# A change to a kernel

A Trainium2 kernel in raw Bass. Each change is traced through the code before it is run; then its result is given, and at the end why.

## The inputs

From the reference program:

~~~python
kernel_name = 'mk_conv_preact_d2_conv_nchw96_d9cb63'
~~~

The reference program's inputs, by name, type and shape:

~~~text
x: float32 [4, 96, 48, 48]
L0_conv_w1: float32 [192, 96]
L0_conv_b1: float32 [192]
L0_conv_w2: float32 [96, 192]
L0_conv_b2: float32 [96]
L0_conv_ln_w: float32 [96]
L0_conv_ln_b: float32 [96]
L1_conv_in_proj_w: float32 [384, 96]
L1_conv_conv_w: float32 [192, 1, 3, 3]
L1_conv_conv_b: float32 [192]
L1_conv_x_proj_w: float32 [4, 38, 192]
L1_conv_dt_proj_w: float32 [4, 192, 6]
L1_conv_dt_proj_b: float32 [4, 192]
L1_conv_A_log: float32 [4, 192, 16]
L1_conv_Ds: float32 [4, 192]
L1_conv_ln_g: float32 [192]
L1_conv_ln_b: float32 [192]
L1_conv_c1_w: float32 [384, 192, 1, 1]
L1_conv_c1_b: float32 [384]
L1_conv_bn1_g: float32 [384]
L1_conv_bn1_b: float32 [384]
L1_conv_bn1_m: float32 [384]
L1_conv_bn1_v: float32 [384]
L1_conv_c2_w: float32 [384, 1, 3, 3]
L1_conv_c2_b: float32 [384]
L1_conv_bn2_g: float32 [384]
L1_conv_bn2_b: float32 [384]
L1_conv_bn2_m: float32 [384]
L1_conv_bn2_v: float32 [384]
L1_conv_c3_w: float32 [96, 384, 1, 1]
L1_conv_c3_b: float32 [96]
L1_conv_se1_w: float32 [48, 96]
L1_conv_se1_b: float32 [48]
L1_conv_se2_w: float32 [96, 48]
L1_conv_se2_b: float32 [96]
~~~

## The kernel

This version passes the check below. Parts that the changes do not touch are left out, as marked.

~~~python
from contextlib import ExitStack
import concourse.bass as bass
from concourse import mybir
BATCH, C, H, W = 4, 96, 48, 48
L = H * W
E = 192
NSTATE = 16
RANK = 6
HALF_WIN = 6
ROWS = 8
CH = ROWS * W
NCH = L // CH
TQ_Y, TQ_X = 8, 16
KEY_Y, KEY_X = TQ_Y + 2 * HALF_WIN, TQ_X + 2 * HALF_WIN
KEYS = KEY_Y * KEY_X
KC = 4 * KEY_X
# ... lines 17 to 19 left out
PADW = W + 2
PADN = PADW * PADW
QS = 6
PC = L // 3
# ... lines 24 to 26 left out
RING = 12
# ... lines 28 to 31 left out
Y_BANK, V_BANK, C_BANK = 0, (2, 4), 6
# ... lines 33 to 37 left out
CUB_SCALE = 3 ** -0.5
LOG_MARGIN = 6e-8
NEG = -1e30
XR = 2 * RANK
def key_origin(i, j):
# ... lines 43 to 49 stand in the diff
        ("lng", 2), ("lnb", 2), ("c1b", 3), ("bn1g", 3), ("bn1b", 3), ("bn1m", 3), ("bn1v", 3),
        ("c2w", 27), ("c2b", 3), ("bn2g", 3), ("bn2b", 3), ("bn2m", 3), ("bn2v", 3),
        ("c3b", 1), ("se1b", 1), ("se2b", 1)]
BACK = [("c1a", 2 * E), ("c1bm", 2 * E), ("c3", 3 * C), ("se1", E // 4), ("se2", E // 2)]
def columns(table):
    at, out = 0, {}
# ... lines 56 to 59 left out
PCOL, PWIDTH = columns(PACK)
BCOL, BWIDTH = columns(BACK)
XPM, XPD = 128, 32 + XR
# ... lines 63 to 65 left out
        self.sem = ctx.enter_context(nc.semaphore(name))
        self.per = per
    def at(self, b, k=None):
        return b * self.per + (self.per if k is None else k)
def build(nc, x, pack, back, xpw, masks, maskq, sels, out):
    f32, bf16 = mybir.dt.float32, mybir.dt.bfloat16
    ALU, ACT, AX = mybir.AluOpType, mybir.ActivationFunctionType, mybir.AxisListType
    with ExitStack() as ctx:
        def sb(name, shape, dt=f32):
            return ctx.enter_context(nc.sbuf_tensor(name, shape, dt))
        def sig(name, per=1):
            return Signal(ctx, nc, name, per)
        PK = sb("packed_weights", [128, PWIDTH])
# ... lines 79 to 81 left out
        MQ = sb("window_query_rows", [24, 128], bf16)
        X1 = sb("x_after_layer0", [C, L])
        XS = [sb(f"scan_input_{g}", [128, L]) for g in range(3)]
        PBC = sb("b_c_split_rows", [96, 4, L], bf16)
        RD = sb("dt_and_c_rows", [128, L])
        U = sb("work", [128, 2 * RING * PC + 8 * PC + L])
        BK = sb("back_weights", [128, BWIDTH])
        SM = sb("small", [128, 128])
        CARRY = SM[:, 0:NSTATE]
        NA = sb("neg_a", [128, QS * NSTATE])
        PS = ctx.enter_context(nc.psum_tensor("psum", [128, 8, 512], f32))
        def w(name, rows=128, lo=0, n=None):
            at, width = PCOL[name]
            return PK[0:rows, at + lo:at + lo + (width - lo if n is None else n)]
        def wb(name, rows=128, lo=0, n=None):
            at, width = BCOL[name]
            return BK[0:rows, at + lo:at + lo + (width - lo if n is None else n)]
        def u(at, width=L, rows=128):
            return U[0:rows, at:at + width]
        def two_banks(bank):
            return PS[:, bank:bank + 2, :].rearrange("p a n -> p (a n)")[:, 0:PC]
# ... lines 103 to 108 left out
        def piece_at(r):
            q, i = divmod(r, 3)
            return (2 - i if q % 2 else i) * PC
        def chunked(ap):
            return ap.rearrange("p (a b) -> p a b", b=CH)
        def image(ap):
            return ap.rearrange("p (h w) -> p h w", w=W)
        def half(h):
            return slice(h * L // 2, (h + 1) * L // 2)
        def ps3(rows, h, lo=0):
            return PS[lo:lo + rows, 3 * h:3 * h + 3, 0:CH]
        def image_t(ap):
            return ap.rearrange("p (w h) -> p h w", h=H)
        def ps6(rows, lo=0):
            return PS[lo:lo + rows, 0:NCH, 0:CH]
        def ps_rows(rows, lo=0):
# ... lines 125 to 128 left out
        def one(name, rows=C, at=0):
            return w(name, rows, at, 1)
        def small(k, rows=C, n=1):
            return SM[0:rows, k:k + n]
        BN_STATS = 0
        MV, VC, DM, MG, STD, RSTD = 36, 38, 39, 40, 42, 44
        T_M8, T_NM, T_E8, T_Z, T_RZ = 46, 62, 64, 80, 116
        S1, B1C, S2, B2C, DSUM = 84, 87, 90, 93, 96
        TSUM, TMEAN, SE1, SE2, LNC = 98, 99, 100, 101, 102
        CT = 104
        EPS5, ONE, CUBB, CUBC, LEAST = 120, 121, 122, 123, 124
        XG, XN, XL, SQ, NR, DD = (k * L for k in range(6))
        HID = [3 * L, 4 * L]
        at = 6 * L
# ... lines 143 to 148 left out
        def tb(name, t, rows=128):
# ... lines 150 to 160 left out
        G = [k * PC for k in range(RING)]
        A = [(RING + k) * PC for k in range(RING)]
        top = 2 * RING * PC
        DL = [top, top + PC]
        CS = [top + 2 * PC, top + 3 * PC]
        UX = [top + 4 * PC, top + 5 * PC]
        TW, TL = top + 6 * PC, top + 7 * PC
        YS = top + 8 * PC
        XP = YS
# ... lines 170 to 180 stand in the diff
        x_in, mask_in, xpw_in, stored = (sig(n) for n in ("x_in", "masks_in", "xpw_in", "stored"))
        gn_stat, gn_mv, gn_mean, gn_mg, gn_dev, gn_vc, gn_var, gn_std, gn_rstd, xg_ready = (
            sig(n, p) for n, p in (("gn_stats", 2 * NCH), ("gn_channel", 2), ("gn_mean", 2), ("gn_mean_sb", 2),
                                   ("gn_dev", 2), ("gn_second", 2), ("gn_var", 2), ("gn_std", 2),
                                   ("gn_rstd", 2), ("gn_out", 2)))
        sq_ready, ssq_ready, nrm_ln, nrm_inv, xn_ready = (sig(n) for n in (
            "squares", "norm2_psum", "norm_ln", "norm_inv", "unit_vectors"))
        mu_ready, dev_ready, dsq_ready, lvar_ready, lvar_ln, linv, lnorm = (sig(n) for n in (
            "ln0_mean", "ln0_dev", "ln0_dev2", "ln0_var", "ln0_var_ln", "ln0_inv", "ln0_scaled"))
        q_ready, k_ready, s_ready, kt_psum, kt_sb, m8_ready, rest_ready, nm_ready, z_ready, exp_ready, exp2_ready, \
            wts_ready, rz_ready, wt_psum, wt_sb, agg_psum, agg_sb, turned_psum, enh_ready = (
                sig(n, TILES) for n in ("queries_copied", "keys_copied", "sims_psum", "keysT_psum", "keysT_sb",
# ... lines 193 to 203 left out
        pbc_in = sig("split_rows_placed", 12 * 16)
        dt_psum, dt_sb, sp_abs, sp_exp, sp_square, sp_ln, sp_quad, sp_cubic, sp_log1p, dlt_ready, cs_ready, \
            ux_ready = (sig(n, p) for n, p in (
# ... lines 207 to 210 left out
        a_ready, g_ready, gu_ready, b_full, v_ready, scanned, y_added = (
            sig(n, PIECES) for n in ("decay", "guard", "guard_dlt_x", "b_in_psum", "scan_term", "scanned", "y_added"))
        carried = sig("state_saved", QS * 2 * NSTATE)
        c_full = sig("c_in_psum", RUNS * len(BY_DVE))
        ch_dve, ch_pool = sig("c_h_vector", RUNS * len(BY_DVE)), sig("c_h_gpsimd", RUNS * len(BY_POOL))
# ... lines 216 to 226 stand in the diff
        ftap, btap = sig("conv_taps", 8), sig("conv2_taps", 16)
        fconv, bconv = sig("conv_sum", 1), sig("conv2_sum", 2)
        tmean, se1_psum, se1_ready, se2_psum, se2_ready, se_plus, out_ready = (sig(n) for n in (
            "t_mean", "se1_psum", "se1_out", "se2_psum", "se2_out", "se_factor", "out_ready"))
        settled = {e.engine: sig(f"settled_{k}") for k, e in
                   enumerate((nc.sync, nc.gpsimd, nc.scalar, nc.vector))}
        setup_v, setup_a = sig("setup_vector"), sig("setup_scalar")
# ... lines 234 to 245 left out
        def saved(b, t):
            q, rest = divmod(t, 3 * NSTATE)
            return carried.sem, carried.at(b, q * 2 * NSTATE + rest + 1)
# ... lines 249 to 252 left out
        def alone(eng, *waits):
            for signal, count in waits:
                eng.wait_ge(signal.sem, count)
            eng.sem_inc(settled[eng.engine].sem, 1)
        block = ctx.enter_context(nc.Block())
        @block.sync
        def _(sp):
            sp.dma_start(PK[:, :], pack).then_inc(loaded.sem, 16)
            sp.dma_start(SEL[:, :], sels).then_inc(loaded.sem, 16)
            sp.dma_start(MQ[:, :], maskq).then_inc(loaded.sem, 16)
            sp.dma_start(BK[:, :], back).then_inc(loaded.sem, 16)
            with sp.Fori(0, BATCH) as b:
                alone(sp, (x_free, x_free.at(b)))
                sp.dma_start(X0, x[bass.ds(b * C, C), :]).then_inc(x_in.sem, 16)
                sp.dma_start(MK, masks).then_inc(mask_in.sem, 16)
                sp.wait_ge(x1_ready.sem, x1_ready.at(b))
                sp.dma_start(u(XP, XPW), xpw).then_inc(xpw_in.sem, 16)
# ... lines 270 to 273 left out
                sp.wait_ge(hi_ready.sem, hi_ready.at(b))
                place(0, HI)
                sp.wait_ge(c_rows_ready.sem, c_rows_ready.at(b))
                sp.dma_start(CD[:, :], RD[64:128, :]).then_inc(c_saved.sem, 16)
                sp.wait_ge(mid_ready.sem, mid_ready.at(b))
                place(1, MID)
                sp.wait_ge(lo_ready.sem, lo_ready.at(b))
                place(2, LO)
                sp.wait_ge(c_saved.sem, c_saved.at(b))
                for t in range(PIECES):
# ... lines 284 to 287 left out
                    at = piece_at(r)
                    turn, k = divmod(by_pool(t), CRING)
                    if turn:
                        sp.wait_ge(ch_pool.sem, ch_pool.at(b, by_pool(t) + 1 - CRING))
                    for lo in (0, 64):
# ... lines 293 to 299 stand in the diff
        def _(pool):
            pool.sem_inc(x_free.sem, 1)
            pool.sem_inc(stored.sem, 16)
            pool.sem_inc(ready.sem, 1)
            with pool.Fori(0, BATCH) as b:
                xn_img, xg_img = image(u(XN, L, C)), image(u(XG, L, C))
                def copies(t):
                    i, j = divmod(t, NT_X)
                    ky, kx = key_origin(i, j)
                    alone(pool, *([(kt_psum, kt_psum.at(b, t - 1))] if t >= 2 else []))
# ... lines 310 to 323 left out
                nc.gpsimd.memset(u(PAD[0], 2 * PADN), 0.0).then_inc(pad_zero.sem, 1)
# ... lines 325 to 346 left out
                def after_scan(t):
                    r, n = divmod(t, NSTATE)
                    if n in BY_POOL:
# ... lines 350 to 352 left out
                        nc.gpsimd.tensor_tensor(ring(A, t), ring(G, t), CR[:, k * PC:(k + 1) * PC], ALU.mult)\
                            .then_inc(ch_pool.sem, 1)
                cubic(0)
                dlt_x(0)
                for t in range(PIECES + LEAD):
                    if t < PIECES:
# ... lines 359 to 365 stand in the diff
                alone(pool, (low_zero, low_zero.at(b, 2)))
                nc.gpsimd.memset(u(PAD2[0], 3 * PADN), 0.0).then_inc(pad2_zero.sem, 1)
        @block.scalar
        def _(act):
            f = nc.scalar.activation
            act.wait_ge(loaded.sem, LOADS)
            act.wait_ge(setup_v.sem, 1)
            f(small(CT, 128, 3), w("bn1v"), ACT.Sqrt, bias=small(EPS5, 128)).then_inc(setup_a.sem, 1)
            f(small(CT + 3, 128, 3), w("bn2v"), ACT.Sqrt, bias=small(EPS5, 128)).then_inc(setup_a.sem, 1)
            f(NA[:, :], w("alog"), ACT.Copy, scale=-1.0).then_inc(setup_a.sem, 1)
            act.wait_ge(ready.sem, CONSTS)
            act.wait_ge(setup_a.sem, 3)
            with act.Fori(0, BATCH) as b:
                def group_norm(l):
                    act.wait_ge(gn_var.sem, gn_var.at(b, l + 1))
                    f(small(STD), PS[0:C, 7, 1:2], ACT.Sqrt, bias=small(EPS5)).then_inc(gn_std.sem, 1)
                def inverse_root(dst, src, bias, ln, done):
                    f(chunked(dst), src, ACT.Ln, bias=bias).then_inc(ln.sem, 1)
                    act.wait_ge(ln.sem, ln.at(b))
                    f(dst, dst, ACT.Exp, scale=-0.5).then_inc(done.sem, 1)
                group_norm(0)
                act.wait_ge(xg_ready.sem, xg_ready.at(b, 1))
                f(u(SQ, L, C), u(XG, L, C), ACT.Square).then_inc(sq_ready.sem, 1)
# ... lines 389 to 391 left out
                f(u(SQ, L, C), u(DD, L, C), ACT.Square).then_inc(dsq_ready.sem, 1)
# ... lines 393 to 395 left out
                for t in range(TILES):
# ... lines 397 to 399 left out
                    f(nm, m8[:, 0:1], ACT.Copy, scale=-1.0).then_inc(nm_ready.sem, 1)
# ... lines 401 to 408 left out
                    f(tb("exp", t).rearrange("p (a n) -> p a n", a=2), PS[:, 2 * p:2 * p + 2, 0:KEYS // 2],
                      ACT.Exp, bias=nm).then_inc(exp_ready.sem, 1)
                    if t >= 2:
                        act.wait_ge(wt_psum.sem, wt_psum.at(b, t - 1))
                    f(tb("wts", t), tb("rest", t), ACT.Exp, bias=nm).then_inc(exp2_ready.sem, 1)
# ... lines 414 to 416 left out
                    f(tb("keysT", t, KC), PS[0:KC, 6, 0:NKC * C], ACT.Copy).then_inc(kt_sb.sem, 1)
# ... lines 418 to 438 left out
                f(image_t(XS[2][64:128, :]), image(U[64:128, ACC:ACC + L]), ACT.Silu,
                  bias=PK[64:128, PCOL["convb"][0] + 1:PCOL["convb"][0] + 2]).then_inc(xs_ready.sem, 1)
# ... lines 441 to 474 left out
                def split_mid(h):
                    act.wait_ge(r1_ready.sem, r1_ready.at(b, h + 1))
                    f(MID[:, half(h)], u(R1 + h * L // 2, L // 2), ACT.Copy).then_inc(mid_ready.sem, 1)
                for h in range(2):
                    act.wait_ge(rd_psum.sem, rd_psum.at(b, h + 1))
                    f(chunked(RD[0:XPD, half(h)]), ps3(XPD, h), ACT.Copy).then_inc(rd_ready.sem, 1)
# ... lines 481 to 492 left out
                for r in range(RUNS):
                    act.wait_ge(dlt_ready.sem, dlt_ready.at(b, r + 1))
                    act.wait_ge(cs_ready.sem, cs_ready.at(b, r + 1))
                    def decay(n):
# ... lines 497 to 500 left out
                        f(ring(A, t), u(DL[r % 2], PC), ACT.Exp, scale=NA[:, k:k + 1]).then_inc(a_ready.sem, 1)
                    def guard(n):
                        t = r * NSTATE + n
                        k = r // 3 * NSTATE + n
                        if t >= RING:
                            act.wait_ge(*product(b, t - RING))
                            if carries(t - RING):
                                old = t - RING
                                m = old % NSTATE
                                last = G[old % RING] + (0 if old // NSTATE // 3 % 2 else PC - 1)
                                act.wait_ge(scanned.sem, scanned.at(b, old + 1))
                                f(CARRY[:, m:m + 1], U[:, last:last + 1], ACT.Copy).then_inc(carried.sem, 1)
# ... lines 513 to 516 left out
                    for block_no in range(NSTATE // BLOCK):
                        parts = (guard, decay) if block_no % 2 == 0 else (decay, guard)
                        for part in parts:
# ... lines 520 to 522 left out
                                part(n)
                            if ahead and block_no == 0 and part == decay:
                                if r >= 1:
                                    raw_dt(r + 1)
                                softplus_abs(r + 1)
                            if ahead and block_no == 1 and part == decay:
# ... lines 529 to 546 stand in the diff
                        act.wait_ge(c1_psum.sem, c1_psum.at(b, 2 * k + h + 1))
                        f(interior(u(PAD2[k], PADN))[:, 3 * h:3 * h + 3], ps_rows(128)[:, 3 * h:3 * h + 3],
                          ACT.Relu, bias=small(B1C + k, 128), scale=small(S1 + k, 128)).then_inc(c1_pad.sem, 1)
                for k in range(2):
                    act.wait_ge(bconv.sem, bconv.at(b, k + 1))
                    f(u(MIX[k]), u(MIX[k]), ACT.Relu, bias=small(B2C + k, 128),
                      scale=small(S2 + k, 128)).then_inc(mix_ready.sem, 1)
                for h in range(2):
                    act.wait_ge(c2_psum.sem, c2_psum.at(b, h + 1))
                    f(chunked(u(MIX[2] + h * L // 2, L // 2)), ps3(128, h), ACT.Relu, bias=small(B2C + 2, 128),
                      scale=small(S2 + 2, 128)).then_inc(mix_ready.sem, 1)
# ... lines 558 to 561 left out
                f(small(TMEAN), small(TSUM), ACT.Copy, scale=1.0 / L).then_inc(tmean.sem, 1)
# ... lines 563 to 566 left out
                f(small(SE2), PS[0:C, 7, 3:4], ACT.Sigmoid, bias=one("se2b")).then_inc(se2_ready.sem, 1)
# ... lines 568 to 570 left out
        def _(pe):
            mm = nc.tensor.matmul
            ident = w("ident")
            pe.wait_ge(loaded.sem, LOADS)
            pe.wait_ge(ready.sem, CONSTS)
            def plane(lhs_rhs, rows, done, lo=0, halves=None):
                for c in range(NCH):
                    if halves is not None and c % 3 == 0:
                        if c == 3:
                            last.then_inc(done.sem, 1)
                        if halves:
                            signal, count = halves[c // 3]
                            pe.wait_ge(signal.sem, count)
                    for k, (lhs, rhs) in enumerate(lhs_rhs):
                        last = mm(PS[lo:lo + rows, c, 0:CH], lhs, rhs(c), start=(k == 0),
                                  stop=(k == len(lhs_rhs) - 1))
                last.then_inc(done.sem, 1)
            def cut(ap):
                return lambda c: ap[:, c * CH:(c + 1) * CH]
            def turned(ap):
                v = ap.rearrange("p (w h) -> p h w", h=H)
                return lambda c: v[:, c * ROWS:(c + 1) * ROWS, :]
# ... lines 593 to 597 left out
            with pe.Fori(0, BATCH) as b:
                def group_norm(l):
                    pe.wait_ge(gn_mv.sem, gn_mv.at(b, l + 1))
                    mm(PS[0:C, 7, 0:1], w("gmean", C), small(MV), start=True, stop=True).then_inc(gn_mean.sem, 1)
                    pe.wait_ge(gn_vc.sem, gn_vc.at(b, l + 1))
                    mm(PS[0:C, 7, 1:2], w("gmean", C), small(VC), start=True, stop=True).then_inc(gn_var.sem, 1)
# ... lines 604 to 613 left out
                def sims(t):
# ... lines 615 to 625 left out
                    for hf in range(2):
                        last = mm(PS[:, 2 * (t % 2) + hf, 0:KEYS // 2], MQ[:, :],
# ... lines 628 to 630 left out
                def aggregate(t):
# ... lines 632 to 635 left out
                    for k in range(NKC):
                        last = mm(PS[:, 7, 0:C], tb("wtsT", t, KC)[:, k * 128:(k + 1) * 128],
                                  tb("keysT", t, KC)[:, k * C:(k + 1) * C], start=(k == 0), stop=(k == NKC - 1))
                    last.then_inc(agg_psum.sem, 1)
                def turn_keys(t):
                    if t >= 1:
                        pe.wait_ge(kt_sb.sem, kt_sb.at(b, t))
                    for k in range(NKC):
                        last = nc.tensor.transpose(PS[0:KC, 6, k * C:(k + 1) * C],
                                                   tb("keys", t, C)[:, k * KC:(k + 1) * KC], w("ident", C, 0, C))
                    last.then_inc(kt_psum.sem, 1)
                def turn_weights(t):
# ... lines 648 to 650 left out
                    for k in range(NKC):
                        last = nc.tensor.transpose(PS[0:KC, 4 + k // 4, (k % 4) * 128:(k % 4) * 128 + 128],
# ... lines 653 to 670 left out
                for k in range(2):
                    plane([(w("w1", C, k * C, C), cut(u(XL, L, C)))], C, hid_psum,
                          halves=[(hid_ready, hid_ready.at(b, h + 1)) for h in range(2)] if k else ())
                plane([(w("w2", C, k * C, C), cut(u(HID[k], L, C))) for k in range(2)], C, ffn_psum,
                      halves=[(hid_ready, hid_ready.at(b, h + 3)) for h in range(2)])
# ... lines 676 to 678 left out
                plane([(w("in_b", C), cut(u(FG, L, C)))], 128, xi_psum,
                      halves=[(xi_pad, xi_pad.at(b, h + 1)) for h in range(2)])
# ... lines 681 to 684 left out
                def dt_product(r):
                    g, s = divmod(r // 3, 2)
                    at = piece_at(r)
                    for c0, cw in PC_CUTS:
                        last = mm(PS[:, C_BANK + c0 // 512, 0:cw],
# ... lines 690 to 700 left out
                for c in range(3):
                    last = dt_rows(c, 1)
                last.then_inc(rd_psum.sem, 1)
                for g in (2, 0, 1):
                    for c in range(3, 6):
                        last = dt_rows(c, g)
# ... lines 707 to 709 left out
                for h in range(2):
                    pe.wait_ge(rd_ready.sem, rd_ready.at(b, h + 1))
                    for c in range(3 * h, 3 * h + 3):
                        for g in range(3):
                            last = mm(PS[0:XPM, c, 0:CH], u(XP + g * XPM, XPM), XS[g][:, c * CH:(c + 1) * CH],
                                      start=(g == 0), stop=(g == 2))
                    last.then_inc(xp_psum.sem, 1)
                pe.wait_ge(dt_sb.sem, dt_sb.at(b, 1))
                dt_product(1)
                def broadcast(r, n, which, bank, done):
# ... lines 720 to 726 left out
                    for c0, cw in PC_CUTS:
                        last = mm(PS[:, bank + c0 // 512, 0:cw], spread,
                                  PBC[:, 2 * which + s, at + c0:at + c0 + cw], start=True, stop=True)
                    last.then_inc(done.sem, 1)
# ... lines 731 to 736 left out
                def add_y(t):
                    r, n = divmod(t, NSTATE)
                    pe.wait_ge(*product(b, t))
                    if n == 0 and r >= 1:
                        pe.wait_ge(y_out.sem, y_out.at(b, r))
                    for c0, cw in PC_CUTS:
                        last = mm(PS[:, Y_BANK + c0 // 512, 0:cw], ident,
                                  ring(A, t)[:, c0:c0 + cw], start=(n == 0), stop=(n == NSTATE - 1),
                                  skip_group_check=True)
                    last.then_inc(y_added.sem, 1)
                for t in range(PIECES):
# ... lines 748 to 760 left out
                    if n in BY_DVE:
                        pe.wait_ge(*product(b, t))
                        after = by_dve(t) + 1
                        r1, k1 = divmod(after, len(BY_DVE))
                        if dt_here and n == DT_AT:
                            dt_product(r + 2)
                        elif r1 < RUNS and not (k1 == 0 and in_c_bank(r1 + 1)):
# ... lines 768 to 793 stand in the diff
                plane([(wb("c3", 128, k * C, C), cut(u(MIX[k]))) for k in range(3)], C, c3_psum,
                      halves=[(mix_ready, mix_ready.at(b, h + 3)) for h in range(2)])
                pe.wait_ge(tmean.sem, tmean.at(b))
                mm(PS[0:E // 4, 7, 2:3], wb("se1", C), small(TMEAN), start=True, stop=True)\
                    .then_inc(se1_psum.sem, 1)
                pe.wait_ge(se1_ready.sem, se1_ready.at(b))
                mm(PS[0:C, 7, 3:4], wb("se2", E // 4), small(SE1, E // 4), start=True, stop=True)\
                    .then_inc(se2_psum.sem, 1)
        @block.vector
        def _(dve):
            v = nc.vector
            v.memset(small(EPS5, 128), 1e-5)
# ... lines 806 to 813 left out
            for k, (cb, g, bb, m, sc, off) in enumerate((("c1b", "bn1g", "bn1b", "bn1m", S1, B1C),
# ... lines 815 to 817 left out
                v.tensor_tensor(dif, w(cb), w(m), ALU.subtract).then_inc(setup_v.sem, 1)
                steps += 2
                dve.wait_ge(setup_v.sem, steps)
                v.tensor_tensor(small(sc, 128, 3), w(g), inv, ALU.mult).then_inc(setup_v.sem, 1)
                steps += 1
                dve.wait_ge(setup_v.sem, steps)
                v.tensor_tensor(dif, dif, small(sc, 128, 3), ALU.mult).then_inc(setup_v.sem, 1)
                steps += 1
                dve.wait_ge(setup_v.sem, steps)
                v.tensor_tensor(small(off, 128, 3), dif, w(bb), ALU.add).then_inc(setup_v.sem, 1)
# ... lines 828 to 832 left out
            with dve.Fori(0, BATCH) as b:
                def group_norm(l, src, dst):
                    stats = small(BN_STATS, C, 6 * NCH).rearrange("p (a k) -> p a k", k=6)
                    for c in range(NCH):
                        v.bn_stats(stats[:, c, :], src[:, c * CH:(c + 1) * CH]).then_inc(gn_stat.sem, 1)
# ... lines 838 to 840 left out
                    v.tensor_copy(small(MG + l), PS[0:C, 7, 0:1]).then_inc(gn_mg.sem, 1)
                    dve.wait_ge(gn_mg.sem, gn_mg.at(b, l + 1))
                    v.tensor_tensor(small(DM), small(MV), small(MG + l), ALU.subtract).then_inc(gn_dev.sem, 1)
# ... lines 844 to 866 left out
                for t in range(TILES + 2):
# ... lines 868 to 895 left out
                    if r >= 0:
# ... lines 897 to 899 left out
                        v.scalar_tensor_tensor(out=dst, in0=dst, scalar=one("ln0b"),
                                               in1=PS[0:C, 7, 128:256].rearrange("p (h w) -> p h w", w=TQ_X),
                                               op0=ALU.add, op1=ALU.add).then_inc(enh_ready.sem, 1)
                dve.wait_ge(enh_ready.sem, enh_ready.at(b))
                v.tensor_tensor(X1[:, :], u(XL, L, C), X0, ALU.add).then_inc(x1_part.sem, 1)
                dve.wait_ge(ffn_psum.sem, ffn_psum.at(b))
                dve.wait_ge(x1_part.sem, x1_part.at(b))
                v.scalar_tensor_tensor(out=chunked(X1[:, :]), in0=ps6(C), scalar=one("b2"), in1=chunked(X1[:, :]),
                                       op0=ALU.add, op1=ALU.add).then_inc(x1_ready.sem, 1)
                dve.wait_ge(x1_ready.sem, x1_ready.at(b))
                def diagonals(at, weights, done):
                    v.tensor_tensor(u(at, 9 * 128).rearrange("p (k m) -> p k m", k=9),
                                    w("ident").unsqueeze(1).broadcast_to([128, 9, 128]),
                                    weights.unsqueeze(2).broadcast_to([128, 9, 128]), ALU.mult)\
                        .then_inc(done.sem, 1)
                def depthwise(acc, pad, weights, lo, tap, done):
                    pv = pad.rearrange("p (h w) -> p h w", w=PADW)
                    for k in range(9):
                        src, wk = pv[:, k // 3:k // 3 + H, k % 3:k % 3 + W], weights[:, k:k + 1]
                        if k == 0:
                            v.tensor_scalar(image(acc), src, wk, None, ALU.mult).then_inc(tap.sem, 1)
                        else:
                            dve.wait_ge(tap.sem, tap.at(b, lo + k))
                            v.scalar_tensor_tensor(out=image(acc), in0=src, scalar=wk, in1=image(acc),
                                                   op0=ALU.mult, op1=ALU.add)\
                                .then_inc(tap.sem if k < 8 else done.sem, 1)
# ... lines 926 to 929 left out
                for h in range(2):
                    dve.wait_ge(hi_ready.sem, hi_ready.at(b, h + 1))
                    v.tensor_tensor(chunked(u(R1 + h * L // 2, L // 2)), ps3(128, h), chunked(HI[:, half(h)]),
                                    ALU.subtract).then_inc(r1_ready.sem, 1)
# ... lines 934 to 936 left out
                def log1p(r):
                    dve.wait_ge(sp_cubic.sem, sp_cubic.at(b, r + 1))
                    dve.wait_ge(sp_ln.sem, sp_ln.at(b, r + 1))
                    v.scalar_tensor_tensor(out=log_at(r), in0=log_at(r), scalar=LOG_MARGIN, in1=u(TW, PC),
                                           op0=ALU.add, op1=ALU.min).then_inc(sp_log1p.sem, 1)
                def dlt(r):
                    dve.wait_ge(sp_log1p.sem, sp_log1p.at(b, r + 1))
                    v.scalar_tensor_tensor(out=u(DL[r % 2], PC), in0=u(DL[r % 2], PC), scalar=0.0, in1=log_at(r),
                                           op0=ALU.max, op1=ALU.add).then_inc(dlt_ready.sem, 1)
                def cumsum(r):
                    q, i = divmod(r, 3)
                    dve.wait_ge(dlt_ready.sem, dlt_ready.at(b, r + 1))
                    d, least, o = u(DL[r % 2], PC), log_at(r), u(CS[r % 2], PC)
                    if q % 2:
                        d, least, o = d[:, ::-1], least[:, ::-1], o[:, ::-1]
# ... lines 952 to 966 stand in the diff
                def times_b(t):
                    vk = two_banks(V_BANK[t % 2])
                    dve.wait_ge(gu_ready.sem, gu_ready.at(b, t + 1))
                    dve.wait_ge(b_full.sem, b_full.at(b, t + 1))
                    v.tensor_tensor(vk, ring(G, t), vk, ALU.mult).then_inc(v_ready.sem, 1)
                times_b(0)
                for r in range(RUNS):
                    q, i = divmod(r, 3)
                    for n in range(NSTATE):
                        t = r * NSTATE + n
                        gk, ak, vk = ring(G, t), ring(A, t), two_banks(V_BANK[t % 2])
# ... lines 978 to 988 left out
                        if n in BY_DVE:
                            dve.wait_ge(scanned.sem, scanned.at(b, t + 1))
                            dve.wait_ge(c_full.sem, c_full.at(b, by_dve(t) + 1))
                            v.tensor_tensor(ak, gk, two_banks(C_BANK), ALU.mult).then_inc(ch_dve.sem, 1)
                        if r + 1 < RUNS and n == slot(r, FIRST_LOG1P_AT, LOG1P_AT):
                            log1p(r + 1)
                        if r + 1 < RUNS and n == slot(r, FIRST_DLT_AT, DLT_AT):
# ... lines 996 to 1021 stand in the diff
                dve.wait_ge(se2_ready.sem, se2_ready.at(b))
                v.tensor_scalar(small(SE2), small(SE2), 1.0, None, ALU.add).then_inc(se_plus.sem, 1)
                dve.wait_ge(se_plus.sem, se_plus.at(b))
                v.scalar_tensor_tensor(out=u(OUT, L, C), in0=u(T3, L, C), scalar=small(SE2), in1=X1[:, :],
                                       op0=ALU.mult, op1=ALU.add).then_inc(out_ready.sem, 1)
                dve.wait_ge(out_ready.sem, out_ready.at(b))
def kernel(**inputs):
    import numpy as np
# ... lines 1030 to 1036 left out
    pk = np.zeros((128, PWIDTH), np.float32)
    def put(table, arr, name, value, lo=0, row=0):
        value = value.reshape(value.shape[0], -1)
        at, width = table[name]
        assert lo + value.shape[1] <= width
        arr[row:row + value.shape[0], at + lo:at + lo + value.shape[1]] = value
    def P(name, value, lo=0, row=0):
        put(PCOL, pk, name, value, lo, row)
    P("ident", np.eye(128, dtype=np.float32))
    same = (np.arange(C)[:, None] // 3 == np.arange(C)[None, :] // 3)
    P("gmean", np.where(same, np.float32(1 / 3), np.float32(0)))
# ... lines 1048 to 1053 stand in the diff
    ip = l1["in_proj_w"]
    P("in_a", ip[0:128].T)
    P("in_b", ip[128:192].T)
    P("in_b", ip[128:192].T, 64)
    P("z_a", ip[E:E + 128].T)
    P("z_b", ip[E + 128:2 * E].T)
    for s in range(2):
        for i, k in enumerate((s, 2 + s)):
            wt = l1["dt_proj_w"][k].T
            row = 32 * s + RANK * i
            P("dtw", wt[:, 0:128], i * 128, row)
            P("dtw", wt[:, 128:192], 256 + 64 * i, row)
# ... lines 1066 to 1084 left out
    for name, src in (("lng", "ln_g"), ("lnb", "ln_b")):
        P(name, l1[src][0:128, None])
        P(name, l1[src][128:192, None], 1)
    for name, src in (("c1b", "c1_b"), ("bn1g", "bn1_g"), ("bn1b", "bn1_b"), ("bn1m", "bn1_m"), ("bn1v", "bn1_v"),
                      ("c2b", "c2_b"), ("bn2g", "bn2_g"), ("bn2b", "bn2_b"), ("bn2m", "bn2_m"), ("bn2v", "bn2_v")):
# ... lines 1090 to 1103 left out
    for s in range(2):
        for i, k in enumerate((s, 2 + s)):
            wt = l1["x_proj_w"][k].T
            parts = [(xp, 64 * bc + 32 * s + NSTATE * i, wt[:, RANK + NSTATE * bc:RANK + NSTATE * (bc + 1)])
# ... lines 1108 to 1112 left out
    eye = np.eye(2 * NSTATE, dtype=np.float32)
# ... lines 1114 to 1143 left out
~~~

## The check

Each version is built for the chip and then run in the instruction-level simulator with its race detector on. The run must end, and the outputs must be finite and agree with the reference within bounds. A version can fail by a data race, a semaphore race, a deadlock, NaN or inf, wrong values, a read of memory that it has not written, or a refusal by the build. The simulator fills memory that was never written with NaN and refuses most reads of bytes that still belong to an earlier tile.

## Change 1, to the kernel above

~~~diff
--- before.py
+++ after.py
@@ -43,7 +43,7 @@
     return (min(max(TQ_Y * i - HALF_WIN, 0), H - KEY_Y), min(max(TQ_X * j - HALF_WIN, 0), W - KEY_X))
 def kind(i, n):
     return 0 if i == 0 else (2 if i == n - 1 else 1)
-PACK = [("ident", 128), ("gmean", C), ("mean96", C), ("sum96", C), ("mean192", 128),
+PACK = [("ident", 128), ("gmean", C), ("mean96", C), ("sum96", C), ("mean192", 128), ("dev_a", 128), ("dev_b", 64), ("minus_mean", 128),
         ("w1", 2 * C), ("w2", 2 * C), ("in_a", 128), ("in_b", 128), ("z_a", 128), ("z_b", 64),
         ("dtw", 3 * 128), ("b1", 2), ("b2", 1), ("ln0w", 1), ("ln0b", 1),
         ("convw", 18), ("convb", 2), ("dtb", QS), ("alog", QS * NSTATE), ("ds", 8),
@@ -170,11 +170,11 @@
         assert T2 + L // 2 <= top
         YA, YB, SA, SBQ, SD = (k * L for k in range(5))
         PAD2 = [5 * L + k * PADN for k in range(3)]
-        ZG = PAD2[2] + PADN
-        BDIAG = ZG + L
+        BDIAG = PAD2[2] + PADN
         assert BDIAG + 9 * 128 <= YS + L
         MIX = [4 * L, 3 * L, 2 * L]
         T3, OUT = 0, L
+        ZG, ZA = XS[1], XS[2]
         loaded = sig("weights_loaded")
         ready = sig("constants_ready")
         x_free = sig("x_plane_free")
@@ -216,11 +216,13 @@
         c_saved = sig("c_rows_in_dram", 16)
         c_ring = [sig(f"c_ring_{k}", 32 * RUNS * len(BY_POOL) // CRING) for k in range(CRING)]
         y_out = sig("y_run_out", RUNS)
-        ys_psum, ys_sb, ymu_psum, yd_ready, ysq_ready, yvar_psum, yvar_ln, yinv, yunit = (
-            sig(n, p) for n, p in (("ys_psum", 2), ("ys", 2), ("y_mean", 1), ("y_dev", 2), ("y_dev2", 2),
-                                   ("y_var", 1), ("y_var_ln", 1), ("y_inv", 1), ("y_unit", 2)))
+        dev_psum, yd_ready, ysq_ready, yvar_psum, yvar_ln, yinv, yunit = (sig(n, p) for n, p in (
+            ("y_dev_psum", 4), ("y_dev", 4), ("y_dev2", 4), ("y_var", 2), ("y_var_ln", 2), ("y_inv", 2),
+            ("y_unit", 4)))
+        y_low = sig("y_run_low_rows", 3)
+        za_sb = sig("z_copied", 2)
         zg_ready, z_psum, u_ready, pad2_zero, bdiag, c1_psum, c1_pad, c2_psum, mix_ready, c3_psum, t3_ready = (
-            sig(n, p) for n, p in (("z_input", 1), ("z_psum", 2), ("gated", 2), ("pads2_zero", 1),
+            sig(n, p) for n, p in (("z_input", 1), ("z_psum", 4), ("gated", 4), ("pads2_zero", 1),
                                    ("conv2_diag", 1), ("c1_psum", 6), ("c1_padded", 6), ("c2_psum", 2),
                                    ("c2_out", 4), ("c3_psum", 2), ("c3_out", 1)))
         low_zero = sig("second_group_rows_zero", 2)
@@ -293,7 +295,7 @@
                         row = 32 * s + n + (NSTATE if g == 1 or (g == 2 and lo) else 0)
                         sp.dma_start(CR[lo:lo + 64, k * PC:(k + 1) * PC],
                                      CD[row:row + 1, at:at + PC].broadcast_to([64, PC])).then_inc(c_ring[k].sem, 16)
-                sp.wait_ge(ys_psum.sem, ys_psum.at(b))
+                sp.wait_ge(dev_psum.sem, dev_psum.at(b))
                 sp.sem_inc(x_free.sem, 1)
             sp.wait_ge(stored.sem, 16 * (BATCH + 1))
         @block.gpsimd
@@ -359,7 +361,7 @@
                         guard_dlt_x(t)
                     if t >= LEAD:
                         after_scan(t - LEAD)
-                alone(pool, (ys_psum, ys_psum.at(b, 1)), (carried, carried.at(b)))
+                alone(pool, (y_out, y_out.at(b)), (carried, carried.at(b)))
                 nc.gpsimd.memset(U[64:128, YB:YB + L], 0.0).then_inc(low_zero.sem, 1)
                 alone(pool, (low_zero, low_zero.at(b, 1)))
                 nc.gpsimd.memset(U[64:128, SBQ:SBQ + L], 0.0).then_inc(low_zero.sem, 1)
@@ -529,18 +531,19 @@
                                 softplus_exp(r + 1)
                                 softplus_square(r + 1)
                                 softplus_ln(r + 1)
-                act.wait_ge(y_out.sem, y_out.at(b))
-                act.wait_ge(carried.sem, carried.at(b))
-                act.wait_ge(ys_psum.sem, ys_psum.at(b, 1))
-                f(chunked(u(YA)), ps6(128), ACT.Identity, bias=small(DSUM, 128)).then_inc(ys_sb.sem, 1)
-                act.wait_ge(ys_psum.sem, ys_psum.at(b, 2))
-                f(chunked(u(YB, L, 64)), ps6(64), ACT.Identity, bias=small(DSUM + 1, 64)).then_inc(ys_sb.sem, 1)
-                act.wait_ge(yd_ready.sem, yd_ready.at(b, 1))
-                f(u(SA), u(YA), ACT.Square).then_inc(ysq_ready.sem, 1)
-                act.wait_ge(yd_ready.sem, yd_ready.at(b, 2))
-                f(u(SBQ, L, 64), u(YB, L, 64), ACT.Square).then_inc(ysq_ready.sem, 1)
-                act.wait_ge(yvar_psum.sem, yvar_psum.at(b))
-                inverse_root(u(SD), ps6(128), small(EPS5, 128), yvar_ln, yinv)
+                for h in range(2):
+                    act.wait_ge(z_psum.sem, z_psum.at(b, h + 1))
+                    f(chunked(ZA[:, half(h)]), PS[:, 2 + 3 * h:5 + 3 * h, 0:CH], ACT.Copy).then_inc(za_sb.sem, 1)
+                for k, (at, rows) in enumerate(((SA, 128), (SBQ, 64))):
+                    for h in range(2):
+                        act.wait_ge(dev_psum.sem, dev_psum.at(b, 2 * k + h + 1))
+                        f(chunked(u(at, L, rows)[:, half(h)]), ps3(rows, h), ACT.Square).then_inc(ysq_ready.sem, 1)
+                for h in range(2):
+                    act.wait_ge(yvar_psum.sem, yvar_psum.at(b, h + 1))
+                    f(chunked(u(SD)[:, half(h)]), ps3(128, h), ACT.Ln, bias=small(EPS5, 128)).then_inc(yvar_ln.sem, 1)
+                for h in range(2):
+                    act.wait_ge(yvar_ln.sem, yvar_ln.at(b, h + 1))
+                    f(u(SD)[:, half(h)], u(SD)[:, half(h)], ACT.Exp, scale=-0.5).then_inc(yinv.sem, 1)
                 act.wait_ge(pad2_zero.sem, pad2_zero.at(b))
                 for k in range(3):
                     for h in range(2):
@@ -768,26 +771,37 @@
                             broadcast(r1, BY_DVE[k1], 1, C_BANK, c_full)
                 for t in range(PIECES - LAG, PIECES):
                     add_y(t)
+                def half_plane(lhs_rhs, rows, bank, h, done):
+                    for c in range(3 * h, 3 * h + 3):
+                        for k, (lhs, rhs) in enumerate(lhs_rhs):
+                            last = mm(PS[0:rows, bank + c % 3, 0:CH], lhs, rhs(c), start=(k == 0),
+                                      stop=(k == len(lhs_rhs) - 1))
+                    last.then_inc(done.sem, 1)
+                pe.wait_ge(zg_ready.sem, zg_ready.at(b))
+                for h in range(2):
+                    half_plane([(w("z_a", C), cut(ZG[0:C, :]))], 128, 2 + 3 * h, h, z_psum)
                 pe.wait_ge(y_out.sem, y_out.at(b))
-                plane([(ident, cut(XS[0][:, :])), (ident, turned(XS[1][:, :]))], 128, ys_psum)
-                pe.wait_ge(ys_sb.sem, ys_sb.at(b, 1))
-                plane([(ident[:, 0:64], cut(XS[2][:, :])), (ident[:, 64:128], turned(XS[2][:, :]))], 64, ys_psum)
-                pe.wait_ge(ys_sb.sem, ys_sb.at(b, 2))
+                pe.wait_ge(y_low.sem, y_low.at(b))
+                for h in range(2):
+                    pe.wait_ge(za_sb.sem, za_sb.at(b, h + 1))
+                    half_plane([(w("dev_a"), cut(XS[0])), (w("minus_mean"), cut(RD))], 128, 3 * h, h, dev_psum)
+                for h in range(2):
+                    pe.wait_ge(yd_ready.sem, yd_ready.at(b, h + 1))
+                    pe.wait_ge(ysq_ready.sem, ysq_ready.at(b, h + 1))
+                    half_plane([(w("dev_b"), cut(RD)), (w("minus_mean")[:, 0:64], cut(XS[0]))], 64, 3 * h, h, dev_psum)
                 pe.wait_ge(low_zero.sem, low_zero.at(b))
-                plane([(w("mean192"), cut(u(YA))), (w("mean192"), cut(u(YB)))], 128, ymu_psum)
-                pe.wait_ge(yd_ready.sem, yd_ready.at(b))
-                pe.wait_ge(ysq_ready.sem, ysq_ready.at(b))
-                plane([(w("mean192"), cut(u(SA))), (w("mean192"), cut(u(SBQ)))], 128, yvar_psum)
-                pe.wait_ge(yvar_ln.sem, yvar_ln.at(b))
-                pe.wait_ge(zg_ready.sem, zg_ready.at(b))
-                plane([(w("z_a", C), cut(u(ZG, L, C)))], 128, z_psum)
-                pe.wait_ge(u_ready.sem, u_ready.at(b, 1))
-                plane([(w("z_b", C), cut(u(ZG, L, C)))], 64, z_psum)
-                pe.wait_ge(u_ready.sem, u_ready.at(b, 2))
+                for h in range(2):
+                    pe.wait_ge(yd_ready.sem, yd_ready.at(b, h + 3))
+                    pe.wait_ge(ysq_ready.sem, ysq_ready.at(b, h + 3))
+                    half_plane([(w("mean192"), cut(u(SA))), (w("mean192"), cut(u(SBQ)))], 128, 3 * h, h, yvar_psum)
+                for h in range(2):
+                    pe.wait_ge(yvar_ln.sem, yvar_ln.at(b, h + 1))
+                    half_plane([(w("z_b", C), cut(ZG[0:C, :]))], 64, 3 * h, h, z_psum)
                 for k in range(3):
                     plane([(wb("c1a", 128, k * 128, 128), cut(u(YA))),
                            (wb("c1bm", 128, k * 128, 128), cut(u(YB)))], 128, c1_psum,
-                          halves=[(c1_pad, c1_pad.at(b, 2 * k + h - 1)) for h in range(2)] if k else ())
+                          halves=[(c1_pad, c1_pad.at(b, 2 * k + h - 1)) if k else (u_ready, u_ready.at(b, 2 * h + 2))
+                                  for h in range(2)])
                 pe.wait_ge(c1_pad.sem, c1_pad.at(b))
                 pe.wait_ge(bdiag.sem, bdiag.at(b))
                 plane(taps(u(PAD2[2], PADN), u(BDIAG, 9 * 128)), 128, c2_psum, halves=())
@@ -952,15 +966,34 @@
                     last = CS[(r + 1) % 2] + (0 if q % 2 else PC - 1)
                     v.tensor_tensor_scan(o, d, least, U[:, last:last + 1] if i else 0.0, ALU.add, ALU.max)\
                         .then_inc(cs_ready.sem, 1)
+                def turned_piece(ap, at):
+                    return ap.rearrange("p (h w) -> p w h", w=W)[:, at // H:(at + PC) // H, :]
+                def by_column(ap):
+                    return ap.rearrange("p (w h) -> p w h", h=H)
                 def y_run(r):
-                    at = piece_at(r)
+                    at, g, bank = piece_at(r), r // 6, two_banks(Y_BANK)
                     dve.wait_ge(y_added.sem, y_added.at(b, (r + 1) * NSTATE))
                     if r // 3 % 2 == 0:
-                        v.tensor_copy(u(YS + at, PC), two_banks(Y_BANK)).then_inc(y_out.sem, 1)
+                        if g == 1:
+                            dve.wait_ge(y_out.sem, y_out.at(b, 6))
+                            v.tensor_tensor(by_column(u(YS + at, PC)), turned_piece(XS[0], at), by_column(bank),
+                                            ALU.add).then_inc(y_out.sem, 1)
+                        else:
+                            v.tensor_copy(u(YS + at, PC), bank).then_inc(y_out.sem, 1)
                     else:
                         dve.wait_ge(y_out.sem, y_out.at(b, 3 * (r // 3)))
-                        v.tensor_tensor(XS[r // 6][:, at:at + PC], u(YS + at, PC), two_banks(Y_BANK), ALU.add)\
-                            .then_inc(y_out.sem, 1)
+                        if g == 0:
+                            v.scalar_tensor_tensor(out=XS[0][:, at:at + PC], in0=u(YS + at, PC), scalar=small(DSUM, 128),
+                                                   in1=bank, op0=ALU.add, op1=ALU.add).then_inc(y_out.sem, 1)
+                        elif g == 1:
+                            v.tensor_tensor(turned_piece(XS[0], at), by_column(u(YS + at, PC)), by_column(bank),
+                                            ALU.add).then_inc(y_out.sem, 1)
+                        else:
+                            v.scalar_tensor_tensor(out=RD[0:64, at:at + PC], in0=u(YS + at, PC, 64),
+                                                   scalar=small(DSUM + 1, 64), in1=bank[0:64], op0=ALU.add,
+                                                   op1=ALU.add).then_inc(y_low.sem, 1)
+                            v.tensor_tensor(turned_piece(RD[64:128, :], at), by_column(U[64:128, YS + at:YS + at + PC]),
+                                            by_column(bank[64:128]), ALU.add).then_inc(y_out.sem, 1)
                 log1p(0)
                 dlt(0)
                 cumsum(0)
@@ -996,26 +1029,33 @@
                             dlt(r + 1)
                         if r + 1 < RUNS and n == slot(r, FIRST_CUMSUM_AT, CUMSUM_AT):
                             cumsum(r + 1)
+                v.tensor_scalar(ZG[0:C, :], X1[:, :], small(MG + 1), small(RSTD + 1), ALU.subtract, ALU.mult)\
+                    .then_inc(zg_ready.sem, 1)
                 y_run(RUNS - 1)
-                dve.wait_ge(ys_psum.sem, ys_psum.at(b, 1))
-                v.tensor_scalar(u(ZG, L, C), X1[:, :], small(MG + 1), small(RSTD + 1), ALU.subtract, ALU.mult)\
-                    .then_inc(zg_ready.sem, 1)
+                parts = ((YA, 128), (YB, 64))
+                for k, (at, rows) in enumerate(parts):
+                    for h in range(2):
+                        dve.wait_ge(dev_psum.sem, dev_psum.at(b, 2 * k + h + 1))
+                        v.tensor_copy(chunked(u(at, L, rows)[:, half(h)]), ps3(rows, h)).then_inc(yd_ready.sem, 1)
                 diagonals(BDIAG, w("c2w", 128, 18, 9), bdiag)
-                dve.wait_ge(ymu_psum.sem, ymu_psum.at(b))
-                v.tensor_tensor(chunked(u(YA)), chunked(u(YA)), ps6(128), ALU.subtract).then_inc(yd_ready.sem, 1)
-                v.tensor_tensor(chunked(u(YB, L, 64)), chunked(u(YB, L, 64)), ps6(64), ALU.subtract)\
-                    .then_inc(yd_ready.sem, 1)
-                dve.wait_ge(yinv.sem, yinv.at(b))
-                parts = ((YA, 128, 0), (YB, 64, 1))
-                for at, rows, k in parts:
-                    v.scalar_tensor_tensor(out=u(at, L, rows), in0=u(at, L, rows), scalar=one("lng", rows, k),
-                                           in1=u(SD, L, rows), op0=ALU.mult, op1=ALU.mult).then_inc(yunit.sem, 1)
-                for at, rows, k in parts:
-                    dve.wait_ge(yunit.sem, yunit.at(b, k + 1))
-                    dve.wait_ge(z_psum.sem, z_psum.at(b, k + 1))
-                    v.scalar_tensor_tensor(out=chunked(u(at, L, rows)), in0=chunked(u(at, L, rows)),
-                                           scalar=one("lnb", rows, k), in1=ps6(rows), op0=ALU.add, op1=ALU.mult)\
-                        .then_inc(u_ready.sem, 1)
+                for h in range(2):
+                    dve.wait_ge(yinv.sem, yinv.at(b, h + 1))
+                    for k, (at, rows) in enumerate(parts):
+                        y = u(at, L, rows)[:, half(h)]
+                        dve.wait_ge(yd_ready.sem, yd_ready.at(b, 2 * k + h + 1))
+                        v.scalar_tensor_tensor(out=y, in0=y, scalar=one("lng", rows, k), in1=u(SD, L, rows)[:, half(h)],
+                                               op0=ALU.mult, op1=ALU.mult).then_inc(yunit.sem, 1)
+                    for k, (at, rows) in enumerate(parts):
+                        y = chunked(u(at, L, rows)[:, half(h)])
+                        dve.wait_ge(yunit.sem, yunit.at(b, 2 * h + k + 1))
+                        if k == 0:
+                            dve.wait_ge(za_sb.sem, za_sb.at(b, h + 1))
+                            z = chunked(ZA[:, half(h)])
+                        else:
+                            dve.wait_ge(z_psum.sem, z_psum.at(b, 3 + h))
+                            z = ps3(64, h)
+                        v.scalar_tensor_tensor(out=y, in0=y, scalar=one("lnb", rows, k), in1=z, op0=ALU.add,
+                                               op1=ALU.mult).then_inc(u_ready.sem, 1)
                 for k in range(2):
                     dve.wait_ge(c1_pad.sem, c1_pad.at(b, 2 * k + 2))
                     depthwise(u(MIX[k]), u(PAD2[k], PADN), w("c2w", 128, 9 * k, 9), 8 * k, btap, bconv)
@@ -1048,6 +1088,10 @@
     P("mean96", np.full((C, C), 1 / 96, np.float32))
     P("sum96", np.ones((C, C), np.float32))
     P("mean192", np.full((128, 128), 1 / 192, np.float32))
+    eye64 = np.eye(64, dtype=np.float32)
+    P("dev_a", np.eye(128, dtype=np.float32) - np.float32(1 / 192))
+    P("dev_b", np.concatenate([eye64, eye64]) - np.float32(1 / 192))
+    P("minus_mean", np.full((128, 128), -1 / 192, np.float32))
     P("w1", l0["w1"].T)
     P("w2", l0["w2"][:, 0:C].T)
     P("w2", l0["w2"][:, C:2 * C].T, C)
~~~

### Trace

1. The diff, in order.
- PACK: adds dev_a, dev_b and minus_mean, 320 fp32 columns.
- Layout: BDIAG moves to PAD2[2]+PADN; ZG becomes XS[1] and ZA becomes XS[2].
- Signals: dev_psum (4), yd_ready (4), ysq_ready (4), yvar_psum (2), yvar_ln (2), yinv (2), yunit (4), y_low (3), za_sb (2), z_psum (4) and gated (4) replace the ys set.
- Sync: x_free follows dev_psum. Pool: the YB memset follows y_out and carried.
- Scalar: copies z from banks 2–7, squares straight from PSUM, and runs Ln and Exp by halves.
- PE: half_plane; z_a, dev_a, dev_b, variance and z_b by halves; c1 gated by u_ready.
- Vector: y_run merges directions into XS[0] and RD; ZG is formed earlier; YA and YB are copied from PSUM; the tail runs by halves.
- Host: fills the three matrices.

2. Space. The addition is 1280 bytes per partition. The sizes of SEL and CR are left out, so no total can be formed.

3. Algebra. dev_a on XS[0] plus minus_mean on RD gives XS0[m] − (sum XS0 + sum RD)/192. dev_b is `np.concatenate([eye64, eye64])` less 1/192, so output m is RD[m] + RD[64+m] less the RD share of the mean; minus_mean on XS[0] supplies the rest. Lhs shapes are [128,128] and [128,64]; all host rows are filled. The values agree with the old mean subtraction.

4. y_run by hand; PC = 768, 18 runs, PC//H = 16.
- r=0..2 copy to YS. r=3..5 write XS[0] = YS + DSUM + bank after y_out reaches 3.
- r=6..8 wait for y_out 6, then YS = turned XS[0] + bank; views are [128,16,48] on all three operands.
- r=9..11 wait for 9 and write the turned XS[0]. DSUM enters once.
- r=12..14 copy. r=15..17 wait for 15, write RD[0:64] (y_low +1), then turned RD[64:128] (y_out +1).
Totals are y_out 18 and y_low 3, equal to their declared counts. Each Vector instruction has one PSUM input, and the split halves start at partition 0 or 64 in all operands.

5. Is RD still needed at r=15? dt_product(17) is issued in run 15 (`dt_product(r + 2)`). y_run(15) waits for y_added at 16·16 = 256, an increment of a later matmul, and the Trainium skill says matmuls complete in program order. The DMA `CD[:, :], RD[64:128, :]` precedes the c_ring loads by `sp.wait_ge(c_saved.sem, ...)`, and those feed products that add_y waits on. The RD writes are ordered.

6. XS[1] and XS[2]. ZG is written after the Vector loop, whose last times_b waited on gu_ready for t=287; every dlt_x feeds those products. ZA is written after z_psum, behind zg_ready. X1, MG+1 and RSTD+1 are old values. New data are written before being read.
The views X0 and MK are declared in lines left out. x_free now fires after dev_psum 4, while ZG and ZA are still read. Whether X0 or MK lies in XS[1] or XS[2] cannot be settled from the printed lines.

7. z_a banks. h=0 fills banks 2–4, h=1 fills 5–7, and Scalar reads 2:5 and 5:8. PE already waited on product for all t, so the old V and C contents are finished with. y_run(17) reads banks 0–1 meanwhile, which are disjoint. dev_a h=0 uses 0–2 after y_out 18 and za_sb 1; h=1 uses 3–5 after za_sb 2. Each overwritten bank has been read.

8. dev_psum consumers. PE finishes banks 0–2 and dev_psum becomes 1. Scalar then passes `act.wait_ge(dev_psum.sem, dev_psum.at(b, 2 * k + h + 1))` and runs Square on ps3(128, 0). Vector passes `dve.wait_ge(dev_psum.sem, dev_psum.at(b, 2 * k + h + 1))` and runs `v.tensor_copy(..., ps3(rows, h))` on the same three banks and the same partitions. Does any line order the two reads?
- Scalar has no yd_ready wait before the Squares, and Vector has no ysq_ready wait before the copies.
- PE waits on both only before the next overwrite, so it orders writer against readers, not reader against reader.
- Middle trip, k=0, h=1: both read 3–5 after count 2. Last trip, k=1, h=1: both read 3–5 in 64 rows after count 4.
The Trainium skill's PSUM page states that Scalar and Vector reading one bank × quadrant together raise PSUM_COLLISION, reads against reads included, and return wrong data. The removed code had Scalar alone read ys and Vector alone read the mean. The pair is unordered in all four trips, and both engines are released by the same increment.

9. The other PSUM reuse. dev_b h=0 waits for yd_ready 1 and ysq_ready 1, h=1 for 2. Variance waits for 3, then 4, and low_zero 2, so SA, SBQ and the zero rows exist. z_b waits for yvar_ln 1 and 2. c1 half 0 waits for u_ready 2, half 1 for 4; the order of u_ready is (h0,k0), (h0,k1), (h1,k0), (h1,k1), which fits. yunit 2h+k+1 fits as well. No other bank has two readers released together.

10. U regions. SA, SBQ, SD, YA and YB overlay the G and A rings, whose last reads lie behind add_y and y_out. Scalar dropped its carried wait: the last carry, t=271, is taken at guard(283), before Vector can scan the last run; y_out 18 lies behind that scan. BDIAG covers 19020–20172, over DL and CS[0], written after dev_psum; their readers feed products already waited on. These overlaps close.

11. Deadlock. zg_ready needs only the Vector loop; add_y of the last LAG pieces precedes PE's zg_ready wait; y_run(17) follows ZG. dev_b needs the copies and squares of dev_a, which need nothing later. No cycle appears.

12. Weighing. Arithmetic, counts and data ordering hold in the printed lines. The met fault is step 8: Square and tensor_copy start on the same banks from the same semaphore value, first at dev_psum 1. It is an unordered bank conflict on every batch, though both accesses are reads and a check that asks for a write in the pair would let it through. X0's hidden location is a lesser doubt. The forecast is a PSUM bank conflict reported as a race, with moderate confidence.

Verdict before the run: it fails with a data race (chance of passing: 45 in 100).

### Result

The version failed with a data race.

~~~text
PsumBankConflict: PSUM bank conflict (core 0): Activation READ(psum) and the earlier DVE READ(psum) both use PSUM bank 0, partitions 0-31, and nothing orders them: the earlier instruction is DVE instruction #929 and engine Activation is only synchronized with DVE instructions through #928.
Prior Instruction I-15443 : DVE TensorCopy wait:S[y_dev_psum]>=R[DVE_tmp_15440] out=[dt.float32@work_set:[[26880, 128], [1, 1152]]] in=[dt.float32@psum_set:[[4096, 128], [512, 3], [1, 384]]]  update:S[y_dev]++1
Current Instruction I-6952 : ACT Activation wait:S[y_dev_psum]>=R[Activation_tmp_3339] out=[dt.float32@work_set+4608:[[26880, 128], [1, 1152]]] in=[dt.float32@psum_set:[[4096, 128], [512, 3], [1, 384]], 0, 1, 0] func=ActivationFunctionType.Square  update:S[y_dev2]++1
~~~

## Trying a fix

Step 8 found this fault. The prior instruction I-15443 (DVE #929) is Vector's `tensor_copy`, and the current I-6952 is Scalar's `Square`. Both wait only for `y_dev_psum` and read bank 0, partitions 0-31. The Square needs a `yd_ready` wait at the same half's count, which covers all four halves.

~~~diff
--- before.py
+++ after.py
@@ -538,4 +538,5 @@
                     for h in range(2):
                         act.wait_ge(dev_psum.sem, dev_psum.at(b, 2 * k + h + 1))
+                        act.wait_ge(yd_ready.sem, yd_ready.at(b, 2 * k + h + 1))
                         f(chunked(u(at, L, rows)[:, half(h)]), ps3(rows, h), ACT.Square).then_inc(ysq_ready.sem, 1)
                 for h in range(2):
~~~

Each `Square` now starts after the copy that read the same banks. The copies increment `yd_ready` in the order 2k + h + 1 and wait for no Square of their own half, so no cycle forms. No space or declared count changes. What remains is the doubt of step 6: `x_free` fires after `dev_psum` 4, while `ZG` and `ZA` are still to be read, and the places of `X0` and `MK` are left out. A pass is somewhat more likely. Chance of passing: 66 in 100.

The patched version passed the check.

The run confirms the forecast: with the added wait the conflict is gone, and no second fault appeared; the patched version was not run on a chip. The patch cures the fault. It gives up the overlap of each half's copy with the Square of that half, and keeps squaring straight from PSUM. The kept `dev_psum` wait is now implied by `yd_ready`. The doubt over `X0` and `MK` rested on left-out lines, and the run reported nothing there.

## Why change 1 failed

The deciding rule is the PSUM page's in the Trainium skill: two engines on one bank × quadrant at once collide, reads against reads included. Before the change Scalar alone read the planes behind `ys_psum` and Vector alone read the mean, so none of these planes had two readers.

A chip would be harmed when the reads overlap: that page reports status 1004 and mostly wrong data for colliding readers. That overlap on a chip is not run.

The trace in hindsight. The forecast before the run of the change was right, and step 8 decided it.

Step 10 has one false phrase: the t=271 carry comes "before Vector can scan the last run". It is taken at `guard(283)`, while run 17 starts at t=272, whose guard comes earlier; in guard order the carry precedes the scans from t=283. The conclusion that `y_out` 18 lies behind it is not harmed. `carries` and the scan's own waits are left out.

Step 12's doubt, that a check "that asks for a write in the pair would let it through", is settled: two reads suffice. Step 6's doubt over X0 and MK rested on left-out lines; the patched version keeps that `x_free` placement and passed the simulator.

To carry over. When a change makes Scalar and Vector both read one PSUM bank × quadrant, at the same or at different addresses, check that something orders the two reads against each other. A shared wait on the producer and the producer's waits before the next overwrite do not.
